# A change to a kernel

A Trainium2 kernel in raw Bass. Each change is traced through the code before it is run; then its result is given, and at the end why.

## The inputs

From the reference program:

~~~python
kernel_name = 'mk_prb_d1_jaxref_r8_866db7'
~~~

The reference program's inputs, by name, type and shape:

~~~text
L0_attn_x: float32 [8, 512, 128]
L0_attn_w_qkv: float32 [128, 3072]
L0_attn_w_out: float32 [1024, 128]
L0_attn_b_out: float32 [128]
L0_attn_logit_scale: float32 [16, 1, 1]
L0_ffn_Wqkv: float32 [6, 128, 3072]
L0_ffn_q_scale: float32 [6, 64]
L0_ffn_k_scale: float32 [6, 64]
L0_ffn_Wo: float32 [6, 1024, 128]
L0_ffn_ln_g: float32 [6, 128]
L0_ffn_ln_b: float32 [6, 128]
L0_ffn_W1: float32 [6, 128, 682]
L0_ffn_b1: float32 [6, 682]
L0_ffn_W2: float32 [6, 341, 128]
L0_ffn_b2: float32 [6, 128]
~~~

## The kernel

This version passes the check below. Parts that the changes do not touch are left out, as marked.

~~~python
from contextlib import ExitStack
import numpy as np
import concourse.bass as bass
from concourse import mybir
P = 128
ALU = mybir.AluOpType
ACT = mybir.ActivationFunctionType
F32 = mybir.dt.float32
I32 = mybir.dt.int32
BF16 = mybir.dt.bfloat16
X = mybir.AxisListType.X
DIM = 128
H, DH = 16, 64
PAIRS = H // 2
INNER = H * DH
WIN = 32
KEYS = 2 * WIN
SEQ = 512
NU = SEQ // P
NW = P // WIN
QK_SCALE = 8.0
MAX_LOG_SCALE = float(np.log(1.0 / 0.01))
NORM_FLOOR = 1e-24
EPS = 1e-5
FH = int(DIM * 4 * 2 / 3)
CH = [P, P, FH - 2 * P]
NC = len(CH)
ONES_ROW = 96
NEG = -1e30
RS = 11
RS_POOL = 12
TILES = H * NU
def build(nc, x_in, consts, a_logit, a_bout, a_wqk, a_wv, a_wo, l_wqk, l_wv, l_wo, l_scale, l_w1, l_w2, l_small, out):
    NB = x_in.shape[0]
    L = l_w1.shape[0]
    NBLK = NB * NU
    x_dram = x_in.rearrange("b (k p) d -> p (b k) d", p=P)
    out_dram = out.rearrange("b (k p) d -> b p k d", p=P)
    with ExitStack() as ctx:
        def sb(name, shape, dt=F32):
            return ctx.enter_context(nc.sbuf_tensor(name, shape, dt))
        credits = {}
        def sem(name, credit=0):
            s = ctx.enter_context(nc.semaphore(name))
            credits[name] = (s, credit)
            return s
        def at(name, n):
            return n + credits[name][1]
# ... lines 49 to 51 left out
        xsT = sb("xsT", [P, WIN + SEQ + 1])
        xdup = sb("xdup", [P, NW, 2, KEYS])
        xw = sb("xw", [P, NU, NW, DIM])
        qk = sb("qk", [P, 2 * INNER])
        sq = sb("sq", [P, 2 * INNER])
        t12 = sb("t12", [P, 4 * INNER])
# ... lines 58 to 74 left out
        onesd = sb("onesd", [P, P])
        ss = sb("ss", [P, 2 * H])
        c15 = sb("c15", [P, 2 * H])
        rn = sb("rn", [P, 2 * H])
        rt = sb("rt", [P, 2 * H])
# ... lines 80 to 84 left out
        st = sb("st", [P, NU, 6])
        agg = sb("agg", [P, NU, 2])
# ... lines 87 to 91 left out
        arn = sb("arn", [P, 2, 2 * H])
        art = sb("art", [P, 2, 2 * H])
        amx = sb("amx", [P, 4])
        anm = sb("anm", [P, 4])
        aden = sb("aden", [P, 4])
        ardn = sb("ardn", [P, 4])
        w1 = sb("w1", [P, 2 * FH])
        w1s = sb("w1s", [P, 2 * FH])
        w2 = sb("w2", [P, NC, DIM])
        sm = sb("sm", [P, 2 + 2 * NC])
        b1s = sb("b1s", [P, 2 * NC])
        fh = sb("fh", [P, 2, NC, SEQ])
        ident = cst[:, 0:P]
# ... lines 105 to 111 left out
        yA = y[:].rearrange("p h c -> p (h c)")
        xnb = pn[:, 0:SEQ]
        xnn = qT[:].rearrange("p h c -> p (h c)")[:, 0:SEQ]
        qkA, sqA = (qk[:], t1), (sq[:], t2)
        qnA = (qn[:], xw[:].rearrange("p u w d -> p (u w d)"))
        xnT = xsT[:, WIN:WIN + SEQ]
        fin = qk[:, 0:SEQ]
        fT = qk[:, SEQ:2 * SEQ]
        fdg = qk[:, 2 * SEQ:3 * SEQ]
        fd = sq[:, 0:SEQ]
        fsq = sq[:, SEQ:2 * SEQ]
        fxn = sq[:, 2 * SEQ:3 * SEQ]
        fg = t12[:, 0:2 * SEQ].rearrange("p (s c) -> p s c", s=2)
        ps = ctx.enter_context(nc.psum_tensor("ps", [P, 8 * 512], F32))
        def bank(n, w=1):
            return ps[:, 512 * n:512 * (n + w)]
        pool0, pool1, pool2, pool3 = bank(0, 2), bank(2, 2), bank(4, 2), bank(6, 2)
        ps_out, ps_x = bank(6), bank(7)
        ps_o = ps[:, 0:DIM]
# ... lines 131 to 210 left out
        l_y1sb = sem("l_y1sb", 2)
        l_o = sem("l_o", 1)
        l_x = sem("l_x", 1)
        f_w = sem("f_w")
        f_b = sem("f_b")
        f_bs = sem("f_bs")
        f_in = sem("f_in")
        f_xt = sem("f_xt", 1)
        f_T = sem("f_T")
        f_mu = sem("f_mu")
        f_d = sem("f_d")
        f_sq = sem("f_sq")
        f_var = sem("f_var")
        f_dg = sem("f_dg")
        f_bc = sem("f_bc")
        f_xn = sem("f_xn", 1)
        f_u = sem("f_u", 1)
        f_g = sem("f_g")
        f_h = sem("f_h", 2)
        f_o = sem("f_o", 2)
        f_x = sem("f_x", 2)
        s_fin = sem("s_fin")
        s_out = sem("s_out")
        def keys(odd, u):
            rows = slice(odd * DH, (odd + 1) * DH)
            return (kpad[rows].rearrange("p (a s) c -> p a s c", s=2)[:, :, odd, WIN + u * P:WIN + (u + 1) * P],
                    pool2[rows].rearrange("p (h c) -> p h c", h=PAIRS))
        DEPTH = 5
        def layer_blocks(eng, l, turn, after_first=None):
            g0 = l * NBLK
            for c in range(-DEPTH, 0):
                turn(g0, 0, c, NBLK)
                if c == -DEPTH and after_first:
                    after_first()
            whole = NB - 2
            with eng.Fori(0, whole) as b:
                for c in range(NU):
                    turn(g0 + b * NU, b * NU, c, NBLK)
            for b in range(whole, NB):
                for c in range(NU):
                    turn(g0 + b * NU, b * NU, c, (NB - b) * NU)
        def stages(c, left):
            return [0 <= c + k < left for k in range(DEPTH + 1)]
        def slot(h):
            return h % 2 * PAIRS + h // 2
        def heads(ap, n):
            return ap.rearrange("p (h d) -> p h d", h=n)
        def newton(pool, done, count, root, half, tmp):
            for step in range(RS_POOL):
                to, a, b, op = ((tmp, root, root, ALU.mult), (tmp, tmp, half, ALU.mult),
                                (tmp, c15[:], tmp, ALU.subtract), (root, root, tmp, ALU.mult))[step % 4]
                if step:
                    pool.wait_ge(done, count * RS_POOL + step)
                nc.gpsimd.tensor_tensor(to, a, b, op).then_inc(done, 1)
        def rsqrt(src, dst, tmp, calls, pre, const):
            steps = [0]
            def link(ins):
                steps[0] += 1
                ins.then_inc(s_rs, 1)
                if steps[0] < RS:
                    nc.vector.wait_ge(s_rs, calls * RS + steps[0])
            link(nc.vector.tensor_scalar(src[1], src[0], const, None, pre))
            v = src[1]
            link(nc.vector.tensor_scalar(dst.bitcast(I32), v.bitcast(I32), -0.5, float(0x5F3759DF), ALU.mult, ALU.add))
            for _ in range(3):
                link(nc.vector.scalar_tensor_tensor(out=tmp, in0=dst, scalar=-0.5, in1=dst, op0=ALU.mult, op1=ALU.mult))
                link(nc.vector.tensor_tensor(tmp, tmp, v, ALU.mult))
                link(nc.vector.scalar_tensor_tensor(out=dst, in0=tmp, scalar=1.5, in1=dst, op0=ALU.add, op1=ALU.mult))
        block = ctx.enter_context(nc.Block())
        @block.sync
        def _(sp):
            for s, credit in credits.values():
                if credit:
                    sp.sem_inc(s, credit)
            sp.dma_start(cst[:], consts[:, 0:P + 2 * KEYS]).then_inc(s_ld, 16)
            sp.dma_start(sc[:], a_logit.partition_broadcast(P)).then_inc(s_ld, 16)
            sp.dma_start(boutb[:], a_bout.partition_broadcast(P)).then_inc(s_ld, 16)
            sp.dma_start(tab[:].rearrange("p a b c d -> p (a b c d)"), consts[:, P + 2 * KEYS:]).then_inc(s_ld, 16)
            for b in range(NB):
                sp.dma_start(acc[:, b * SEQ:(b + 1) * SEQ].rearrange("p (k d) -> p k d", k=NU),
                             x_dram[:, b * NU:(b + 1) * NU, :]).then_inc(s_ld, 16)
            def attention_weights(wqk_dram, wv_dram, wo_dram):
                sp.dma_start(wqk[:], wqk_dram).then_inc(s_wa, 16)
                sp.dma_start(wv[:].rearrange("p h d -> p (h d)"), wv_dram).then_inc(s_wa, 16)
                sp.dma_start(wo[:].rearrange("p h d -> p (h d)"), wo_dram).then_inc(s_wa, 16)
            def layer_row(ap, l):
                return ap[bass.ds(l, 1)].rearrange("a p n -> (a p) n")
            def layer_attention_weights(l):
                attention_weights(layer_row(l_wqk, l), layer_row(l_wv, l), layer_row(l_wo, l))
            def ffn_weights(l):
                sp.dma_start(w1[:], layer_row(l_w1, l)).then_inc(s_wf, 16)
                sp.dma_start(w2[:].rearrange("p c d -> p (c d)"), layer_row(l_w2, l)).then_inc(s_wf, 16)
                sp.dma_start(sm[:], layer_row(l_small, l)).then_inc(s_wf, 16)
                sp.dma_start(qks[:].rearrange("p a d -> p (a d)"),
                             l_scale[bass.ds(l, 1)].rearrange("a n -> (a n)").partition_broadcast(P)).then_inc(s_wqs, 16)
            attention_weights(a_wqk, a_wv, a_wo)
            ffn_weights(0)
            sp.wait_ge(a_pj, 2 * NBLK)
            sp.wait_ge(s_m, 1)
            layer_attention_weights(0)
            if L > 1:
                with sp.Fori(1, L) as l:
                    sp.wait_ge(l_pk, at("l_pk", l * NBLK))
                    layer_attention_weights(l)
                    sp.wait_ge(f_x, at("f_x", l * NB))
                    ffn_weights(l)
            with sp.Fori(0, NB) as b:
                sp.wait_ge(s_fin, b + 1)
                sp.dma_start(out_dram[bass.ds(b, 1)].rearrange("b p k d -> p (b k) d"),
                             x[:, bass.ds(b * SEQ, SEQ)].rearrange("p (k d) -> p k d", k=NU)).then_inc(s_out, 16)
            sp.wait_ge(s_out, 16 * NB)
        @block.gpsimd
        def _(pool):
            nc.gpsimd.memset(onesd[:], 1.0 / DIM).then_inc(s_avg, 1)
            nc.gpsimd.memset(c15[:], 1.5).then_inc(s_avg, 1)
            pool.wait_ge(s_avg, 2)
            with pool.Fori(0, NB) as b:
                pool.wait_ge(a_xn, b + 1)
                nc.gpsimd.tensor_copy(x[:, bass.ds(b * SEQ, SEQ)], xnn).then_inc(a_xcp, 1)
                for u in range(NU):
                    g = b * NU + u
                    pool.wait_ge(a_gs, g + 1)
                    newton(pool, a_rs, g, arn[:, u % 2], ass[:, u % 2], art[:, u % 2])
            pool.wait_ge(a_acc, at("a_acc", NB))
            nc.gpsimd.memset(xsT[:], 0.0).then_inc(s_zero, 1)
            nc.gpsimd.memset(kpad[:], 0.0).then_inc(s_zero, 1)
            def turn(g, lb, c, left):
                has = stages(c, left)
                if has[3]:
                    n = c + 3
                    pool.wait_ge(l_rq, at("l_rq", g + (n + 1)))
                    nc.gpsimd.tensor_tensor(t1[:, 0:INNER], t1[:, 0:INNER], t2[:, 0:INNER], ALU.add).then_inc(l_rotq, 1)
                if has[1]:
                    n = c + 1
                    pool.wait_ge(l_rd, g + (n + 1))
                    pool.wait_ge(l_pt, at("l_pt", g + n))
                    nc.gpsimd.tensor_tensor(heads(pn[:], H), heads(es[:], H),
                                            rden[:].unsqueeze(2).to_broadcast([P, H, KEYS]), ALU.mult).then_inc(l_p, 1)
                if has[3]:
                    n = c + 3
                    pool.wait_ge(l_rk, at("l_rk", g + (n + 1)))
                    nc.gpsimd.tensor_tensor(t1[:, INNER:2 * INNER], t1[:, INNER:2 * INNER], t2[:, INNER:2 * INNER],
                                            ALU.add).then_inc(l_rotk, 1)
                    pool.wait_ge(l_gs, g + (n + 1))
                    newton(pool, l_rs, g + n, rn[:], ss[:], rt[:])
            with pool.Fori(0, L) as l:
                layer_blocks(pool, l, turn)
        @block.scalar
        def _(act):
            act.wait_ge(s_ld, 16 * (4 + NB))
            act.activation(identb[:], ident, ACT.Copy).then_inc(s_mask, 1)
            for m in range(2):
                act.activation(mask[:, m], cst[:, P + m * KEYS:P + (m + 1) * KEYS].unsqueeze(1)
                               .to_broadcast([P, H // 2, KEYS]), ACT.Copy).then_inc(s_mask, 1)
            act.wait_ge(s_sc, 1)
            act.activation(sc[:], sc[:], ACT.Exp).then_inc(s_sc, 1)
            act.wait_ge(s_sc, 2)
            def copy_tokens(b):
                act.wait_ge(a_xt, b + 1)
                act.activation(xnT, ps_x, ACT.Copy).then_inc(a_xtsb, 1)
# ... lines 371 to 415 left out
            def windows(u):
                a = xsT[:, u * P:u * P + KEYS]
                return bass.AP(a.tensor, a.offset, [list(a.ap[0]), [WIN, NW], [1, KEYS]])
            def copy_y(odd, src):
                return act.activation(y[:].rearrange("p (a s) (w q) -> p s w a q", s=2, w=NW)[:, odd],
                                      src.rearrange("p (w a q) -> p w a q", w=NW, a=PAIRS), ACT.Copy)
            def turn(g, lb, c, left):
# ... lines 423 to 428 left out
                if has[2]:
                    n = c + 2
                    act.wait_ge(l_tq, g + (n + 1))
                    act.wait_ge(l_s, at("l_s", g + n))
                    act.activation(qT[:].rearrange("p h c -> p (h c)"), pool0, ACT.Copy).then_inc(l_qT, 1)
                    act.wait_ge(l_tk, at("l_tk", g + (n + 1)))
                    act.activation(*keys(0, n % NU), ACT.Copy)
                    act.activation(*keys(1, n % NU), ACT.Copy).then_inc(l_kT, 1)
                if has[5]:
                    n = c + 5
                    act.wait_ge(l_xt, at("l_xt", g + (n - 1)))
                    act.activation(xin[:, n % 2], x[:, bass.ds((lb + n) * DIM, DIM)], ACT.Copy).then_inc(l_xin, 1)
                if has[1]:
                    n = c + 1
                    act.wait_ge(l_pt, at("l_pt", g + (n + 1)))
                    act.wait_ge(l_y, at("l_y", g + n))
                    act.activation(pT[:].rearrange("p h c -> p (h c)"), pool2, ACT.Copy).then_inc(l_pT, 1)
                if has[4]:
                    n = c + 4
                    act.wait_ge(l_xw, at("l_xw", g + (n + 1)))
                    act.wait_ge(l_y, at("l_y", g + (n - 3)))
                    act.activation(xw[:, n % NU].rearrange("p w d -> p (w d)"), ps_x, ACT.Copy).then_inc(l_xwsb, 1)
                if has[5]:
                    n = c + 5
# ... lines 453 to 456 left out
                    act.activation(xsT[DH:P, WIN + 1 + u * P:WIN + 1 + (u + 1) * P], ps_x[DH:P, 0:P],
                                   ACT.Copy).then_inc(l_xsT, 1)
                    act.wait_ge(l_xsT, g + (n + 1))
                    act.wait_ge(l_xw, at("l_xw", g + n))
# ... lines 461 to 469 left out
                if has[4]:
                    n = c + 4
                    act.wait_ge(l_pq, g + (n + 1))
                    act.wait_ge(l_ss, at("l_ss", g + n))
                    act.activation(sq[:, 0:INNER], pool3, ACT.Square).then_inc(l_sqq, 1)
                if has[2]:
                    n = c + 2
                    act.wait_ge(l_sub, at("l_sub", g + (n + 1)))
                    act.activation(es[:], es[:], ACT.Exp, scale=QK_SCALE).then_inc(l_e, 1)
            def ffn_in(n, b):
                act.wait_ge(f_xt, at("f_xt", n))
                act.activation(fin, x[:, bass.ds(b * SEQ, SEQ)], ACT.Copy).then_inc(f_in, 1)
            def ffn_copy(n):
                act.wait_ge(f_xt, at("f_xt", n + 1))
                act.activation(fT[0:DH, :], bank(0)[0:DH, :], ACT.Copy)
                act.activation(fT[DH:P, 1:SEQ], bank(0)[DH:P, 0:SEQ - 1], ACT.Copy).then_inc(f_T, 1)
            def ffn_square(n):
                act.wait_ge(f_d, n + 1)
                act.activation(fsq, fd, ACT.Square).then_inc(f_sq, 1)
            def ffn_gelu(n, c):
                act.wait_ge(f_u, at("f_u", n * NC + (c + 1)))
                act.wait_ge(f_h, at("f_h", n * NC + (c - 1)))
                act.activation(fg[0:CH[c], c % 2], bank((5, 7, 5)[c])[0:CH[c], :], ACT.Gelu,
                               bias=b1s[0:CH[c], NC + c:NC + c + 1]).then_inc(f_g, 1)
            act.wait_ge(s_zero, 2)
            act.wait_ge(a_xcp, at("a_xcp", NB))
            with act.Fori(0, L) as l:
                act.wait_ge(f_x, at("f_x", l * NB))
                layer_blocks(act, l, turn)
                act.wait_ge(l_x, at("l_x", l * NBLK + NU))
                ffn_in(l * NB, 0)
                act.wait_ge(f_xt, at("f_xt", l * NB + 1))
                act.activation(fT[DH:P, 0:1], xsT[DH:P, 0:1], ACT.Copy)
                ffn_copy(l * NB)
                act.wait_ge(l_x, at("l_x", (l + 1) * NBLK))
                ffn_in(l * NB + 1, 1)
                ffn_square(l * NB)
                ffn_copy(l * NB + 1)
                ffn_in(l * NB + 2, 2)
                act.wait_ge(f_bs, l + 1)
                def ffn_turn(n, b, ahead):
                    ffn_gelu(n, 0)
                    if ahead >= 1:
                        ffn_square(n + 1)
                    ffn_gelu(n, 1)
                    ffn_gelu(n, 2)
                    if ahead >= 2:
                        ffn_copy(n + 2)
                    if ahead >= 3:
                        ffn_in(n + 3, b + 3)
                with act.Fori(0, NB - 3) as b:
                    ffn_turn(l * NB + b, b, 3)
                for ahead in (2, 1, 0):
                    ffn_turn(l * NB + (NB - 1 - ahead), NB - 1 - ahead, ahead)
        @block.vector
        def _(dve):
            def fold(n):
                dve.wait_ge(s_m, n + 1)
                nc.vector.tensor_copy(mh[:].rearrange("p h d -> p (h d)"), bank(2, 4)).then_inc(s_msb, 1)
            dve.wait_ge(s_ld, 16 * (4 + NB))
            nc.vector.tensor_scalar(sc[:], sc[:], MAX_LOG_SCALE, None, ALU.min).then_inc(s_sc, 1)
            nc.vector.memset(fh[DH:P, :, NC - 1], 0.0).then_inc(s_row, 1)
            dve.wait_ge(s_row, 1)
            nc.vector.memset(fh[ONES_ROW:ONES_ROW + 1, :, NC - 1], 1.0).then_inc(s_row, 1)
            fold(0)
            dve.wait_ge(s_sc, 2)
            with dve.Fori(0, NB) as b:
                for u in range(NU):
                    if u == 0:
                        dve.wait_ge(a_mvc, at("a_mvc", b))
                    stat = nc.vector.bn_stats(st[:, u], acc[:, bass.ds(b * SEQ + u * P, P)])
                stat.then_inc(a_st, 1)
                dve.wait_ge(a_st, b + 1)
                nc.vector.memset(rt[:, 0:NU], 0.0)
                for u in range(NU):
                    stat = nc.vector.bn_aggr(agg[:, u], st[:, u])
                stat.then_inc(a_mv, 1)
                dve.wait_ge(a_mv, at("a_mv", b + 1))
                nc.vector.tensor_copy(mv[:, bass.ds(b * NU, NU)], agg[:]).then_inc(a_mvc, 1)
            dve.wait_ge(a_mvc, at("a_mvc", NB))
            rsqrt((mv[:, :, 1], av[:]), rstd[:], artmp[:], 0, ALU.add, EPS)
            dve.wait_ge(s_rs, RS)
            def normalize_tokens(b):
                tokens = acc[:, bass.ds(b * SEQ, SEQ)]
                dve.wait_ge(a_xcp, at("a_xcp", b))
                nc.vector.tensor_tensor(heads(xnn, NU), heads(tokens, NU),
                                        mv[:, bass.ds(b * NU, NU), 0:1].to_broadcast([P, NU, DIM]), ALU.subtract).then_inc(a_dev, 1)
                dve.wait_ge(a_dev, b + 1)
                nc.vector.tensor_tensor(heads(xnn, NU), heads(xnn, NU),
                                        rstd[:, bass.ds(b * NU, NU)].unsqueeze(2).to_broadcast([P, NU, DIM]),
                                        ALU.mult).then_inc(a_xn, 1)
            def attend(b, more):
                tokens = acc[:, bass.ds(b * SEQ, SEQ)]
                def norms(u):
                    g = b * NU + u
                    half = ass[:, u % 2]
                    dve.wait_ge(a_sq, g + 1)
                    nc.vector.tensor_reduce(half, heads(sqA[u % 2], 2 * H), X, ALU.add).then_inc(a_ss, 1)
                    dve.wait_ge(a_ss, g + 1)
                    nc.vector.tensor_scalar(half, half, NORM_FLOOR, 0.5, ALU.max, ALU.mult).then_inc(a_fl, 1)
                    dve.wait_ge(a_fl, g + 1)
                    nc.vector.tensor_scalar(arn[:, u % 2].bitcast(I32), half.bitcast(I32), -0.5,
                                            float(0x5F3759DF - (1 << 22)), ALU.mult, ALU.add).then_inc(a_gs, 1)
                def normalize(u):
                    g, v = b * NU + u, u % 2
                    dve.wait_ge(a_rs, (g + 1) * RS_POOL)
                    dve.wait_ge(a_t, at("a_t", (g - 1) * 2))
                    nc.vector.tensor_tensor(heads(qnA[v], 2 * H), heads(qkA[v], 2 * H),
                                            arn[:, v].unsqueeze(2).to_broadcast([P, 2 * H, DH]), ALU.mult).then_inc(a_qn, 1)
# ... lines 579 to 609 left out
            FIRST = 1
            def scale_tables(l):
                dve.wait_ge(s_wqs, (l + 1) * 16)
                nc.vector.tensor_tensor(tabl[:, 0].rearrange("p b c d -> p b (c d)"), tab[:, 0].rearrange("p b c d -> p b (c d)"),
                                        qks[:].rearrange("p c d -> p (c d)").unsqueeze(1).to_broadcast([P, NU, 2 * DH]),
                                        ALU.mult)
                for lo, hi in ((0, DH // 2), (DH // 2, 0)):
                    t = nc.vector.tensor_tensor(tabl[:, 1, :, :, lo:lo + DH // 2], tab[:, 1, :, :, lo:lo + DH // 2],
                                                qks[:, :, hi:hi + DH // 2].unsqueeze(1).to_broadcast([P, NU, 2, DH // 2]),
                                                ALU.mult)
                t.then_inc(s_tab, 1)
                dve.wait_ge(s_tab, l + 1)
# ... lines 622 to 631 left out
            def turn(g, lb, c, left):
# ... lines 633 to 639 left out
                if has[3]:
# ... lines 641 to 644 left out
                    rotate(1, n, pool1, l_rk)
                    nc.vector.tensor_reduce(ss[:], heads(sq[:], 2 * H), X, ALU.add).then_inc(l_ss, 1)
                    dve.wait_ge(l_ss, at("l_ss", g + (n + 1)))
                    nc.vector.tensor_scalar(ss[:], ss[:], NORM_FLOOR, 0.5, ALU.max, ALU.mult).then_inc(l_fl, 1)
                    dve.wait_ge(l_fl, g + (n + 1))
                    nc.vector.tensor_scalar(rn[:].bitcast(I32), ss[:].bitcast(I32), -0.5, float(0x5F3759DF - (1 << 22)),
                                            ALU.mult, ALU.add).then_inc(l_gs, 1)
                if has[0]:
                    n = c
                    dve.wait_ge(l_o, at("l_o", g + (n + 1)))
                    xb = x[:, bass.ds((lb + n) * DIM, DIM)]
                    nc.vector.tensor_tensor(xb, xb, ps_o, ALU.add).then_inc(l_x, 1)
                if has[2]:
                    n = c + 2
# ... lines 659 to 662 left out
                    nc.vector.tensor_tensor(heads(es[:], H), heads(pool1, H),
                                            mx[:].unsqueeze(2).to_broadcast([P, H, KEYS]), ALU.subtract).then_inc(l_sub, 1)
                if has[3]:
                    n = c + 3
# ... lines 667 to 670 left out
                    nc.vector.tensor_tensor(heads(qn[:], 2 * H), heads(t1, 2 * H),
                                            rn[:].unsqueeze(2).to_broadcast([P, 2 * H, DH]), ALU.mult).then_inc(l_qn, 1)
                if has[4]:
                    n = c + 4
# ... lines 675 to 678 left out
            def ffn_bias(l):
                dve.wait_ge(s_wf, (l + 1) * 48)
                nc.vector.tensor_scalar(w1s[:], w1[:], sm[:, 0:1], None, ALU.mult).then_inc(f_w, 1)
                dve.wait_ge(f_b, l + 1)
                for half in range(2):
                    c0 = half * NC
                    nc.vector.tensor_tensor(b1s[:, c0:c0 + NC - 1], sm[:, 2 + c0:1 + c0 + NC], bank(1)[:, c0:c0 + NC - 1], ALU.add)
                    last = nc.vector.tensor_tensor(b1s[0:CH[-1], c0 + NC - 1:c0 + NC], sm[0:CH[-1], 1 + c0 + NC:2 + c0 + NC],
                                                   bank(1)[0:CH[-1], c0 + NC - 1:c0 + NC], ALU.add)
                last.then_inc(f_bs, 1)
                dve.wait_ge(f_bs, l + 1)
            def ffn_deviation(n):
                dve.wait_ge(f_mu, n + 1)
                dve.wait_ge(f_xn, at("f_xn", n))
                nc.vector.tensor_tensor(fd, fT, bank(1), ALU.subtract).then_inc(f_d, 1)
            def ffn_rstd(n):
                dve.wait_ge(f_var, n + 1)
                rsqrt((bank(2)[:, 0:NU], ss[:, 0:NU]), rn[:, 0:NU], rt[:, 0:NU], n + FIRST, ALU.add, EPS)
                dve.wait_ge(s_rs, (n + (FIRST + 1)) * RS)
                for k in range(NU):
                    dg = nc.vector.tensor_scalar(fdg[:, k * P:(k + 1) * P], ident, rn[:, k:k + 1], float(DIM),
                                                 ALU.mult, ALU.mult)
                dg.then_inc(f_dg, 1)
            def ffn_norm(n):
                dve.wait_ge(f_bc, n + 1)
                dve.wait_ge(f_u, at("f_u", n * NC))
                nc.vector.tensor_tensor(fxn, fd, bank(3), ALU.mult).then_inc(f_xn, 1)
            def ffn_gate(n, parity, c):
                dve.wait_ge(f_g, n * NC + (c + 1))
                if c == 0:
                    dve.wait_ge(f_o, at("f_o", n - 1))
                nc.vector.scalar_tensor_tensor(out=fh[0:CH[c], parity, c], in0=bank((4, 6, 4)[c])[0:CH[c], :],
                                               scalar=b1s[0:CH[c], c:c + 1], in1=fg[0:CH[c], c % 2],
                                               op0=ALU.add, op1=ALU.mult).then_inc(f_h, 1)
            def ffn_add(n, b):
                dve.wait_ge(f_o, at("f_o", n + 1))
                xb = x[:, bass.ds(b * SEQ, SEQ)]
                nc.vector.tensor_tensor(xb, xb, bank(6), ALU.add).then_inc(f_x, 1)
            with dve.Fori(0, L) as l:
                fold(l + 1)
                scale_tables(l)
                layer_blocks(dve, l, turn)
                n0 = l * NB
                ffn_bias(l)
                ffn_deviation(n0)
                ffn_rstd(n0)
                ffn_norm(n0)
                def ffn_turn(b, parity, first=False, last=False):
                    n = l * NB + b
                    if not last:
                        ffn_deviation(n + 1)
                    ffn_gate(n, parity, 0)
                    ffn_gate(n, parity, 1)
                    if not last:
                        ffn_rstd(n + 1)
                    ffn_gate(n, parity, 2)
                    if not last:
                        ffn_norm(n + 1)
                    if not first:
                        ffn_add(n - 1, b - 1)
                ffn_turn(0, 0, first=True)
                with dve.Fori(0, NB // 2 - 1) as pair:
                    ffn_turn(pair * 2 + 1, 1)
                    ffn_turn(pair * 2 + 2, 0)
                ffn_turn(NB - 1, 1, last=True)
                ffn_add(l * NB + (NB - 1), NB - 1)
            dve.wait_ge(f_x, at("f_x", L * NB))
            with dve.Fori(0, NB) as b:
                xb = x[:, bass.ds(b * SEQ, SEQ)]
                nc.vector.tensor_tensor(xb, xb, acc[:, bass.ds(b * SEQ, SEQ)], ALU.add).then_inc(s_fin, 1)
        @block.tensor
        def _(pe):
            def fold(n):
                pe.wait_ge(s_wa, (n + 1) * 48)
                for h in range(H):
                    rows = slice(h % 2 * DH, (h % 2 + 1) * DH)
                    to = slot(h)
                    m = nc.tensor.matmul(bank(2 + to // 4)[:, to % 4 * DIM:(to % 4 + 1) * DIM], wv[rows, h // 2], wo[rows, h // 2],
                                         start=True, stop=True)
                m.then_inc(s_m, 1)
            def project(src, i, pool):
                for s in range(2):
                    m = nc.tensor.matmul(pool[:, s * 512:(s + 1) * 512], src,
                                         wqk[:, i * INNER + s * 512:i * INNER + (s + 1) * 512], start=True, stop=True)
                return m
            def transposes(i, pool, src):
                for a in range(PAIRS):
                    t = nc.tensor.transpose(pool[:, a * P:(a + 1) * P], src[:, i * INNER + a * P:i * INNER + (a + 1) * P], ident)
                return t
# ... lines 768 to 773 left out
            def transpose_tokens(b):
                pe.wait_ge(a_xn, b + 1)
                for u in range(NU):
                    t = nc.tensor.transpose(ps_x[:, u * P:(u + 1) * P], xnn[:, u * P:(u + 1) * P], ident)
                t.then_inc(a_xt, 1)
            def attend(b, more):
                pe.wait_ge(a_xtsb, b + 1)
                for u in range(NU + 2):
# ... lines 782 to 793 left out
                def scores(n):
                    h, qb = n // NU, n % NU
                    rows = slice(h % 2 * DH, (h % 2 + 1) * DH)
                    if n >= 3:
                        pe.wait_ge(a_e, b * TILES + (n - 2))
                    nc.tensor.matmul(bank(sbank[n % 3]), qTA[rows, h // 2, qb * P:(qb + 1) * P], kTA[rows, h // 2, :],
                                     start=True, stop=True).then_inc(a_s, 1)
# ... lines 801 to 836 left out
            def turn(g, lb, c, left):
# ... lines 838 to 894 left out
                if has[5]:
                    n = c + 5
                    pe.wait_ge(l_xin, g + (n + 1))
                    pe.wait_ge(l_xwsb, at("l_xwsb", g + n))
                    nc.tensor.transpose(ps_x[:, 0:P], xin[:, n % 2], ident).then_inc(l_xt, 1)
                if has[1]:
                    n = c + 1
                    pe.wait_ge(l_pT, g + (n + 1))
                    pe.wait_ge(l_xwsb, at("l_xwsb", g + (n + 1)))
                    pe.wait_ge(l_x, at("l_x", g + n))
                    windows_times(n, (pool2, pool0)).then_inc(l_y, 1)
                if has[4]:
# ... lines 907 to 920 left out
            def windows_times(n, pools):
                for w in range(NW):
                    for odd in range(2):
                        rows = slice(odd * KEYS, (odd + 1) * KEYS)
                        m = nc.tensor.matmul(pools[odd][:, w * PAIRS * WIN:(w + 1) * PAIRS * WIN], xw[rows, n % NU, w],
                                             pT[rows, :, w * WIN:(w + 1) * WIN], start=True, stop=True)
                return m
            def ffn_transpose(n):
                pe.wait_ge(f_in, n + 1)
                for k in range(NU):
                    t = nc.tensor.transpose(bank(0)[:, k * P:(k + 1) * P], fin[:, k * P:(k + 1) * P], ident)
                t.then_inc(f_xt, 1)
            def ffn_mean(n):
                pe.wait_ge(f_T, n + 1)
                nc.tensor.matmul(bank(1), onesd[:], fT, start=True, stop=True).then_inc(f_mu, 1)
            def ffn_variance(n):
                pe.wait_ge(f_sq, n + 1)
                for k in range(NU):
                    m = nc.tensor.matmul(bank(2)[:, k:k + 1], fsq[:, k * P:(k + 1) * P], onesd[:, 0:1], start=True, stop=True)
                m.then_inc(f_var, 1)
            def ffn_spread(n):
                pe.wait_ge(f_dg, n + 1)
                nc.tensor.matmul(bank(3), onesd[:], fdg, start=True, stop=True).then_inc(f_bc, 1)
            def ffn_up(n, c):
                if c == 0:
                    pe.wait_ge(f_xn, at("f_xn", n + 1))
                elif c == 1:
                    pe.wait_ge(f_x, at("f_x", n - 1))
                else:
                    pe.wait_ge(f_h, at("f_h", n * NC + 1))
                for half in range(2):
                    m = nc.tensor.matmul(bank((4, 6, 4)[c] + half)[0:CH[c], :],
                                         w1s[:, half * FH + c * P:half * FH + c * P + CH[c]], fxn, start=True, stop=True)
                m.then_inc(f_u, 1)
            def ffn_down(n, parity, done):
                pe.wait_ge(f_h, at("f_h", done))
                for k in range(NU):
                    for c in range(NC):
                        rows = P if c < NC - 1 else ONES_ROW + 1
                        m = nc.tensor.matmul(bank(6)[:, k * DIM:(k + 1) * DIM], fh[0:rows, parity, c, k * P:(k + 1) * P],
                                             w2[0:rows, c], start=(c == 0), stop=(c == NC - 1))
                m.then_inc(f_o, 1)
            with pe.Fori(0, L) as l:
                fold(l + 1)
                layer_blocks(pe, l, turn, after_first=lambda: pe.wait_ge(s_msb, l + 2))
                pe.wait_ge(l_x, at("l_x", (l + 1) * NBLK))
                ffn_transpose(l * NB)
                pe.wait_ge(s_wf, (l + 1) * 48)
                pe.wait_ge(f_w, l + 1)
                for half in range(2):
                    for c in range(NC):
                        col = half * NC + c
                        m = nc.tensor.matmul(bank(1)[0:CH[c], col:col + 1],
                                             w1[:, half * FH + c * P:half * FH + c * P + CH[c]], sm[:, 1:2], start=True, stop=True)
                m.then_inc(f_b, 1)
                pe.wait_ge(f_bs, l + 1)
                ffn_mean(l * NB)
                ffn_transpose(l * NB + 1)
                ffn_variance(l * NB)
                ffn_spread(l * NB)
                def ffn_turn(b, parity, ahead, first=False):
                    n = l * NB + b
                    ffn_up(n, 0)
                    if ahead >= 1:
                        ffn_mean(n + 1)
                    ffn_up(n, 1)
                    if ahead >= 1:
                        ffn_variance(n + 1)
                    ffn_up(n, 2)
                    if ahead >= 2:
                        ffn_transpose(n + 2)
                    if not first:
                        ffn_down(n - 1, 1 - parity, n * NC + 2)
                    if ahead >= 1:
                        ffn_spread(n + 1)
                ffn_turn(0, 0, 2, first=True)
                with pe.Fori(0, NB // 2 - 2) as pair:
                    ffn_turn(pair * 2 + 1, 1, 2)
                    ffn_turn(pair * 2 + 2, 0, 2)
                ffn_turn(NB - 3, 1, 2)
                ffn_turn(NB - 2, 0, 1)
                ffn_turn(NB - 1, 1, 0)
                pe.wait_ge(f_x, at("f_x", l * NB + (NB - 1)))
                ffn_down(l * NB + (NB - 1), 1, (l + 1) * NB * NC)
def constants():
    q = np.arange(P)[:, None]
    key = np.arange(KEYS)[None, :]
    inside = (q % WIN <= key) & (key <= q % WIN + WIN)
    first = inside & ((q >= WIN) | (key >= WIN))
    masks = [np.where(m, 0.0, NEG) for m in (first, inside)]
    half = np.arange(0, DH, 2, dtype=np.float32)
    inv_freq = (np.float32(1.0) / np.float32(10000.0) ** (half / np.float32(DH))).astype(np.float32)
    t = np.arange(SEQ, dtype=np.float32)
    freqs = t[:, None] * inv_freq[None, :]
    freqs = np.concatenate([freqs, freqs], -1)
    base = (half + np.float32(0.4 * DH)) / np.float32(1.4 * DH)
    scale = base[None, :] ** ((t - SEQ // 2) / np.float32(WIN // 2))[:, None]
    scale = np.concatenate([scale, scale], -1)
    sign = np.where(np.arange(DH) < DH // 2, -1.0, 1.0)
    cos, sin = np.cos(freqs), np.sin(freqs) * sign
    tables = np.stack([np.stack([cos * scale, cos / scale], 1), np.stack([sin * scale, sin / scale], 1)])
    tables = tables.reshape(2, NU, P, 2, DH).transpose(2, 0, 1, 3, 4).reshape(P, -1)
    return np.ascontiguousarray(np.concatenate([np.eye(P)] + masks + [tables], 1).astype(np.float32))
def pairs_of_heads(w):
    lead = w.shape[:-2]
    n = w.shape[-1]
    w = w.reshape(*lead, PAIRS, P, n)
    return np.ascontiguousarray(np.moveaxis(w, -3, -2)).reshape(*lead, P, PAIRS * n)
def kernel(**inputs):
# ... lines 1030 to 1034 left out
    L = wqkv.shape[0]
# ... lines 1036 to 1042 left out
    for half in range(2):
# ... lines 1044 to 1064 left out
    aps = {k: nc.dram_tensor(f"in_{k}", v.shape, F32, kind="ExternalInput").ap() for k, v in arrays.items()}
    out = nc.dram_tensor("out_0_dram", x_in.shape, F32, kind="ExternalOutput").ap()
# ... lines 1067 to 1070 left out
~~~

## The check

Each version is built for the chip and then run in the instruction-level simulator with its race detector on. The run must end, and the outputs must be finite and agree with the reference within bounds. A version can fail by a data race, a semaphore race, a deadlock, NaN or inf, wrong values, a read of memory that it has not written, or a refusal by the build. The simulator fills memory that was never written with NaN and refuses most reads of bytes that still belong to an earlier tile.

## Change 1, to the kernel above

~~~diff
--- before.py
+++ after.py
@@ -95,6 +95,7 @@
         anm = sb("anm", [P, 4])
         aden = sb("aden", [P, 4])
         ardn = sb("ardn", [P, 4])
+        xsh = sb("xsh", [P, 2, NU, DIM])
         w1 = sb("w1", [P, 2 * FH])
         w1s = sb("w1s", [P, 2 * FH])
         w2 = sb("w2", [P, NC, DIM])
@@ -115,13 +116,9 @@
         qkA, sqA = (qk[:], t1), (sq[:], t2)
         qnA = (qn[:], xw[:].rearrange("p u w d -> p (u w d)"))
         xnT = xsT[:, WIN:WIN + SEQ]
-        fin = qk[:, 0:SEQ]
-        fT = qk[:, SEQ:2 * SEQ]
-        fdg = qk[:, 2 * SEQ:3 * SEQ]
-        fd = sq[:, 0:SEQ]
-        fsq = sq[:, SEQ:2 * SEQ]
+        fnt = sq[:, 0:SEQ]
         fxn = sq[:, 2 * SEQ:3 * SEQ]
-        fg = t12[:, 0:2 * SEQ].rearrange("p (s c) -> p s c", s=2)
+        fg = t12[:, 0:NC * SEQ].rearrange("p (s c) -> p s c", s=NC)
         ps = ctx.enter_context(nc.psum_tensor("ps", [P, 8 * 512], F32))
         def bank(n, w=1):
             return ps[:, 512 * n:512 * (n + w)]
@@ -214,19 +211,16 @@
         f_w = sem("f_w")
         f_b = sem("f_b")
         f_bs = sem("f_bs")
-        f_in = sem("f_in")
-        f_xt = sem("f_xt", 1)
-        f_T = sem("f_T")
-        f_mu = sem("f_mu")
-        f_d = sem("f_d")
-        f_sq = sem("f_sq")
-        f_var = sem("f_var")
-        f_dg = sem("f_dg")
-        f_bc = sem("f_bc")
+        f_zero = sem("f_zero")
+        f_ld = (sem("f_ld0"), sem("f_ld1"))
+        f_st = sem("f_st")
+        f_mv = sem("f_mv")
         f_xn = sem("f_xn", 1)
+        f_xt = sem("f_xt")
+        f_T = sem("f_T", 1)
         f_u = sem("f_u", 1)
         f_g = sem("f_g")
-        f_h = sem("f_h", 2)
+        f_h = sem("f_h", 3)
         f_o = sem("f_o", 2)
         f_x = sem("f_x", 2)
         s_fin = sem("s_fin")
@@ -308,12 +302,28 @@
             sp.wait_ge(a_pj, 2 * NBLK)
             sp.wait_ge(s_m, 1)
             layer_attention_weights(0)
+            def shifted_tokens(l):
+                def load(b, slot):
+                    rows = x[:, bass.ds(b * SEQ, SEQ)].rearrange("p (k d) -> p k d", k=NU)
+                    sp.dma_start(xsh[:, slot, :, 0:DH], rows[:, :, 0:DH]).then_inc(f_ld[slot], 16)
+                    sp.dma_start(xsh[1:P, slot, :, DH:DIM], rows[0:P - 1, :, DH:DIM]).then_inc(f_ld[slot], 16)
+                    sp.dma_start(xsh[0:1, slot, 1:NU, DH:DIM], rows[P - 1:P, 0:NU - 1, DH:DIM]).then_inc(f_ld[slot], 16)
+                for b in range(2):
+                    sp.wait_ge(l_x, at("l_x", l * NBLK + (b + 1) * NU))
+                    load(b, b)
+                with sp.Fori(1, NB // 2) as pair:
+                    for slot in range(2):
+                        sp.wait_ge(f_xn, at("f_xn", l * NB + pair * 2 + (slot - 1)))
+                        load(pair * 2 + slot, slot)
+            sp.wait_ge(f_zero, 1)
             if L > 1:
                 with sp.Fori(1, L) as l:
                     sp.wait_ge(l_pk, at("l_pk", l * NBLK))
                     layer_attention_weights(l)
+                    shifted_tokens(l - 1)
                     sp.wait_ge(f_x, at("f_x", l * NB))
                     ffn_weights(l)
+            shifted_tokens(L - 1)
             with sp.Fori(0, NB) as b:
                 sp.wait_ge(s_fin, b + 1)
                 sp.dma_start(out_dram[bass.ds(b, 1)].rearrange("b p k d -> p (b k) d"),
@@ -476,51 +486,30 @@
                     n = c + 2
                     act.wait_ge(l_sub, at("l_sub", g + (n + 1)))
                     act.activation(es[:], es[:], ACT.Exp, scale=QK_SCALE).then_inc(l_e, 1)
-            def ffn_in(n, b):
-                act.wait_ge(f_xt, at("f_xt", n))
-                act.activation(fin, x[:, bass.ds(b * SEQ, SEQ)], ACT.Copy).then_inc(f_in, 1)
             def ffn_copy(n):
-                act.wait_ge(f_xt, at("f_xt", n + 1))
-                act.activation(fT[0:DH, :], bank(0)[0:DH, :], ACT.Copy)
-                act.activation(fT[DH:P, 1:SEQ], bank(0)[DH:P, 0:SEQ - 1], ACT.Copy).then_inc(f_T, 1)
-            def ffn_square(n):
-                act.wait_ge(f_d, n + 1)
-                act.activation(fsq, fd, ACT.Square).then_inc(f_sq, 1)
+                act.wait_ge(f_xt, n + 1)
+                act.activation(fxn, bank(0), ACT.Copy).then_inc(f_T, 1)
             def ffn_gelu(n, c):
                 act.wait_ge(f_u, at("f_u", n * NC + (c + 1)))
-                act.wait_ge(f_h, at("f_h", n * NC + (c - 1)))
-                act.activation(fg[0:CH[c], c % 2], bank((5, 7, 5)[c])[0:CH[c], :], ACT.Gelu,
+                act.wait_ge(f_h, at("f_h", (n - 1) * NC + (c + 1)))
+                act.activation(fg[0:CH[c], c], bank((5, 7, 3)[c])[0:CH[c], :], ACT.Gelu,
                                bias=b1s[0:CH[c], NC + c:NC + c + 1]).then_inc(f_g, 1)
             act.wait_ge(s_zero, 2)
             act.wait_ge(a_xcp, at("a_xcp", NB))
             with act.Fori(0, L) as l:
                 act.wait_ge(f_x, at("f_x", l * NB))
                 layer_blocks(act, l, turn)
-                act.wait_ge(l_x, at("l_x", l * NBLK + NU))
-                ffn_in(l * NB, 0)
-                act.wait_ge(f_xt, at("f_xt", l * NB + 1))
-                act.activation(fT[DH:P, 0:1], xsT[DH:P, 0:1], ACT.Copy)
                 ffn_copy(l * NB)
-                act.wait_ge(l_x, at("l_x", (l + 1) * NBLK))
-                ffn_in(l * NB + 1, 1)
-                ffn_square(l * NB)
-                ffn_copy(l * NB + 1)
-                ffn_in(l * NB + 2, 2)
                 act.wait_ge(f_bs, l + 1)
-                def ffn_turn(n, b, ahead):
+                def ffn_turn(n, more):
                     ffn_gelu(n, 0)
-                    if ahead >= 1:
-                        ffn_square(n + 1)
                     ffn_gelu(n, 1)
                     ffn_gelu(n, 2)
-                    if ahead >= 2:
-                        ffn_copy(n + 2)
-                    if ahead >= 3:
-                        ffn_in(n + 3, b + 3)
-                with act.Fori(0, NB - 3) as b:
-                    ffn_turn(l * NB + b, b, 3)
-                for ahead in (2, 1, 0):
-                    ffn_turn(l * NB + (NB - 1 - ahead), NB - 1 - ahead, ahead)
+                    if more:
+                        ffn_copy(n + 1)
+                with act.Fori(0, NB - 1) as b:
+                    ffn_turn(l * NB + b, True)
+                ffn_turn(l * NB + (NB - 1), False)
         @block.vector
         def _(dve):
             def fold(n):
@@ -528,6 +517,7 @@
                 nc.vector.tensor_copy(mh[:].rearrange("p h d -> p (h d)"), bank(2, 4)).then_inc(s_msb, 1)
             dve.wait_ge(s_ld, 16 * (4 + NB))
             nc.vector.tensor_scalar(sc[:], sc[:], MAX_LOG_SCALE, None, ALU.min).then_inc(s_sc, 1)
+            nc.vector.memset(xsh[0:1, :, 0, DH:DIM], 0.0).then_inc(f_zero, 1)
             nc.vector.memset(fh[DH:P, :, NC - 1], 0.0).then_inc(s_row, 1)
             dve.wait_ge(s_row, 1)
             nc.vector.memset(fh[ONES_ROW:ONES_ROW + 1, :, NC - 1], 1.0).then_inc(s_row, 1)
@@ -687,60 +677,54 @@
                                                    bank(1)[0:CH[-1], c0 + NC - 1:c0 + NC], ALU.add)
                 last.then_inc(f_bs, 1)
                 dve.wait_ge(f_bs, l + 1)
-            def ffn_deviation(n):
-                dve.wait_ge(f_mu, n + 1)
-                dve.wait_ge(f_xn, at("f_xn", n))
-                nc.vector.tensor_tensor(fd, fT, bank(1), ALU.subtract).then_inc(f_d, 1)
-            def ffn_rstd(n):
-                dve.wait_ge(f_var, n + 1)
-                rsqrt((bank(2)[:, 0:NU], ss[:, 0:NU]), rn[:, 0:NU], rt[:, 0:NU], n + FIRST, ALU.add, EPS)
+            def ffn_norm(n, slot, use):
+                dve.wait_ge(f_ld[slot], (use + 1) * 48)
+                for k in range(NU):
+                    stat = nc.vector.bn_stats(st[:, k], xsh[:, slot, k])
+                stat.then_inc(f_st, 1)
+                dve.wait_ge(f_st, n + 1)
+                nc.vector.memset(rt[:, 0:NU], 0.0)
+                for k in range(NU):
+                    stat = nc.vector.bn_aggr(agg[:, k], st[:, k])
+                stat.then_inc(f_mv, 1)
+                dve.wait_ge(f_mv, n + 1)
+                rsqrt((agg[:, :, 1], ss[:, 0:NU]), rn[:, 0:NU], rt[:, 0:NU], n + FIRST, ALU.add, EPS)
                 dve.wait_ge(s_rs, (n + (FIRST + 1)) * RS)
+                dve.wait_ge(f_T, at("f_T", n))
                 for k in range(NU):
-                    dg = nc.vector.tensor_scalar(fdg[:, k * P:(k + 1) * P], ident, rn[:, k:k + 1], float(DIM),
-                                                 ALU.mult, ALU.mult)
-                dg.then_inc(f_dg, 1)
-            def ffn_norm(n):
-                dve.wait_ge(f_bc, n + 1)
-                dve.wait_ge(f_u, at("f_u", n * NC))
-                nc.vector.tensor_tensor(fxn, fd, bank(3), ALU.mult).then_inc(f_xn, 1)
+                    norm = nc.vector.tensor_scalar(fnt[:, k * P:(k + 1) * P], xsh[:, slot, k], agg[:, k, 0:1], rn[:, k:k + 1],
+                                                   ALU.subtract, ALU.mult)
+                norm.then_inc(f_xn, 1)
             def ffn_gate(n, parity, c):
                 dve.wait_ge(f_g, n * NC + (c + 1))
                 if c == 0:
                     dve.wait_ge(f_o, at("f_o", n - 1))
-                nc.vector.scalar_tensor_tensor(out=fh[0:CH[c], parity, c], in0=bank((4, 6, 4)[c])[0:CH[c], :],
-                                               scalar=b1s[0:CH[c], c:c + 1], in1=fg[0:CH[c], c % 2],
+                nc.vector.scalar_tensor_tensor(out=fh[0:CH[c], parity, c], in0=bank((4, 6, 2)[c])[0:CH[c], :],
+                                               scalar=b1s[0:CH[c], c:c + 1], in1=fg[0:CH[c], c],
                                                op0=ALU.add, op1=ALU.mult).then_inc(f_h, 1)
             def ffn_add(n, b):
                 dve.wait_ge(f_o, at("f_o", n + 1))
                 xb = x[:, bass.ds(b * SEQ, SEQ)]
-                nc.vector.tensor_tensor(xb, xb, bank(6), ALU.add).then_inc(f_x, 1)
+                nc.vector.tensor_tensor(xb, xb, bank(1), ALU.add).then_inc(f_x, 1)
             with dve.Fori(0, L) as l:
                 fold(l + 1)
                 scale_tables(l)
                 layer_blocks(dve, l, turn)
-                n0 = l * NB
+                ffn_norm(l * NB, 0, l * (NB // 2))
                 ffn_bias(l)
-                ffn_deviation(n0)
-                ffn_rstd(n0)
-                ffn_norm(n0)
-                def ffn_turn(b, parity, first=False, last=False):
+                def ffn_turn(b, parity, use, first=False, last=False):
                     n = l * NB + b
                     if not last:
-                        ffn_deviation(n + 1)
-                    ffn_gate(n, parity, 0)
-                    ffn_gate(n, parity, 1)
-                    if not last:
-                        ffn_rstd(n + 1)
-                    ffn_gate(n, parity, 2)
-                    if not last:
-                        ffn_norm(n + 1)
+                        ffn_norm(n + 1, 1 - parity, l * (NB // 2) + use)
+                    for c in range(NC):
+                        ffn_gate(n, parity, c)
                     if not first:
                         ffn_add(n - 1, b - 1)
-                ffn_turn(0, 0, first=True)
+                ffn_turn(0, 0, 0, first=True)
                 with dve.Fori(0, NB // 2 - 1) as pair:
-                    ffn_turn(pair * 2 + 1, 1)
-                    ffn_turn(pair * 2 + 2, 0)
-                ffn_turn(NB - 1, 1, last=True)
+                    ffn_turn(pair * 2 + 1, 1, pair + 1)
+                    ffn_turn(pair * 2 + 2, 0, pair + 1)
+                ffn_turn(NB - 1, 1, 0, last=True)
                 ffn_add(l * NB + (NB - 1), NB - 1)
             dve.wait_ge(f_x, at("f_x", L * NB))
             with dve.Fori(0, NB) as b:
@@ -926,45 +910,31 @@
                                              pT[rows, :, w * WIN:(w + 1) * WIN], start=True, stop=True)
                 return m
             def ffn_transpose(n):
-                pe.wait_ge(f_in, n + 1)
+                pe.wait_ge(f_xn, at("f_xn", n + 1))
                 for k in range(NU):
-                    t = nc.tensor.transpose(bank(0)[:, k * P:(k + 1) * P], fin[:, k * P:(k + 1) * P], ident)
+                    t = nc.tensor.transpose(bank(0)[:, k * P:(k + 1) * P], fnt[:, k * P:(k + 1) * P], ident)
                 t.then_inc(f_xt, 1)
-            def ffn_mean(n):
-                pe.wait_ge(f_T, n + 1)
-                nc.tensor.matmul(bank(1), onesd[:], fT, start=True, stop=True).then_inc(f_mu, 1)
-            def ffn_variance(n):
-                pe.wait_ge(f_sq, n + 1)
-                for k in range(NU):
-                    m = nc.tensor.matmul(bank(2)[:, k:k + 1], fsq[:, k * P:(k + 1) * P], onesd[:, 0:1], start=True, stop=True)
-                m.then_inc(f_var, 1)
-            def ffn_spread(n):
-                pe.wait_ge(f_dg, n + 1)
-                nc.tensor.matmul(bank(3), onesd[:], fdg, start=True, stop=True).then_inc(f_bc, 1)
             def ffn_up(n, c):
                 if c == 0:
-                    pe.wait_ge(f_xn, at("f_xn", n + 1))
-                elif c == 1:
-                    pe.wait_ge(f_x, at("f_x", n - 1))
-                else:
-                    pe.wait_ge(f_h, at("f_h", n * NC + 1))
+                    pe.wait_ge(f_T, at("f_T", n + 1))
+                pe.wait_ge(f_h, at("f_h", (n - 1) * NC + (c + 1)))
                 for half in range(2):
-                    m = nc.tensor.matmul(bank((4, 6, 4)[c] + half)[0:CH[c], :],
+                    m = nc.tensor.matmul(bank((4, 6, 2)[c] + half)[0:CH[c], :],
                                          w1s[:, half * FH + c * P:half * FH + c * P + CH[c]], fxn, start=True, stop=True)
                 m.then_inc(f_u, 1)
             def ffn_down(n, parity, done):
                 pe.wait_ge(f_h, at("f_h", done))
+                pe.wait_ge(f_x, at("f_x", n))
                 for k in range(NU):
                     for c in range(NC):
                         rows = P if c < NC - 1 else ONES_ROW + 1
-                        m = nc.tensor.matmul(bank(6)[:, k * DIM:(k + 1) * DIM], fh[0:rows, parity, c, k * P:(k + 1) * P],
+                        m = nc.tensor.matmul(bank(1)[:, k * DIM:(k + 1) * DIM], fh[0:rows, parity, c, k * P:(k + 1) * P],
                                              w2[0:rows, c], start=(c == 0), stop=(c == NC - 1))
                 m.then_inc(f_o, 1)
             with pe.Fori(0, L) as l:
                 fold(l + 1)
                 layer_blocks(pe, l, turn, after_first=lambda: pe.wait_ge(s_msb, l + 2))
                 pe.wait_ge(l_x, at("l_x", (l + 1) * NBLK))
-                ffn_transpose(l * NB)
                 pe.wait_ge(s_wf, (l + 1) * 48)
                 pe.wait_ge(f_w, l + 1)
                 for half in range(2):
@@ -973,34 +943,21 @@
                         m = nc.tensor.matmul(bank(1)[0:CH[c], col:col + 1],
                                              w1[:, half * FH + c * P:half * FH + c * P + CH[c]], sm[:, 1:2], start=True, stop=True)
                 m.then_inc(f_b, 1)
+                ffn_transpose(l * NB)
                 pe.wait_ge(f_bs, l + 1)
-                ffn_mean(l * NB)
-                ffn_transpose(l * NB + 1)
-                ffn_variance(l * NB)
-                ffn_spread(l * NB)
-                def ffn_turn(b, parity, ahead, first=False):
+                def ffn_turn(b, parity, first=False, last=False):
                     n = l * NB + b
-                    ffn_up(n, 0)
-                    if ahead >= 1:
-                        ffn_mean(n + 1)
-                    ffn_up(n, 1)
-                    if ahead >= 1:
-                        ffn_variance(n + 1)
-                    ffn_up(n, 2)
-                    if ahead >= 2:
-                        ffn_transpose(n + 2)
+                    for c in range(NC):
+                        ffn_up(n, c)
+                    if not last:
+                        ffn_transpose(n + 1)
                     if not first:
-                        ffn_down(n - 1, 1 - parity, n * NC + 2)
-                    if ahead >= 1:
-                        ffn_spread(n + 1)
-                ffn_turn(0, 0, 2, first=True)
-                with pe.Fori(0, NB // 2 - 2) as pair:
-                    ffn_turn(pair * 2 + 1, 1, 2)
-                    ffn_turn(pair * 2 + 2, 0, 2)
-                ffn_turn(NB - 3, 1, 2)
-                ffn_turn(NB - 2, 0, 1)
-                ffn_turn(NB - 1, 1, 0)
-                pe.wait_ge(f_x, at("f_x", l * NB + (NB - 1)))
+                        ffn_down(n - 1, 1 - parity, n * NC)
+                ffn_turn(0, 0, first=True)
+                with pe.Fori(0, NB // 2 - 1) as pair:
+                    ffn_turn(pair * 2 + 1, 1)
+                    ffn_turn(pair * 2 + 2, 0)
+                ffn_turn(NB - 1, 1, last=True)
                 ffn_down(l * NB + (NB - 1), 1, (l + 1) * NB * NC)
 def constants():
     q = np.arange(P)[:, None]
~~~

### Trace

1. The hunks, in order.
   - Adds SBUF tensor `xsh` [P, 2, NU, DIM].
   - Drops the `fin`, `fT`, `fdg`, `fd`, `fsq` views. `fnt` is `sq[:, 0:512]`, `fxn` stays `sq[:, 1024:1536]`, and `fg` grows to three 512-column chunks of `t12`.
   - Semaphores: nine removed or redefined, with `f_zero`, `f_ld0/1`, `f_st`, `f_mv`, `f_xt` (credit 0), `f_T` (credit 1) in their place. `f_h` credit becomes 3.
   - SP: `shifted_tokens` loads `xsh` from `x` with three DMAs per batch, 48 per use.
   - ACT: `ffn_copy` bank 0 to `fxn`. Gelu reads banks 5, 7, 3.
   - DVE: memset of `xsh` row 0; `ffn_norm` with bn_stats; gate banks 4, 6, 2; add from bank 1.
   - PE: transpose of `fnt` to bank 0; up into 4/5, 6/7, 2/3; down into bank 1.

2. Bytes of `xsh`: who writes each? The first DMA fills columns 0:64 of all partitions. The second fills partitions 1..127, columns 64:128, all k. The third fills partition 0, k=1..3, columns 64:128. What remains is partition 0, k=0, columns 64:128, in both slots: exactly `memset(xsh[0:1, :, 0, DH:DIM], 0.0)`. The regions are disjoint and `sp.wait_ge(f_zero, 1)` precedes every load. No later DMA touches the zero row. Every byte is written before the first bn_stats.

3. Is the shift right? Token is k*128+p. Partition p takes p-1 with the same k, and partition 0 of block k takes partition 127 of block k-1: `rows[P - 1:P, 0:NU - 1]` into `1:NU`. The former code put bank 0 columns 0:511 at 1:512 for features 64..127, which is the same shift, with column 0 from `xsT`, which Pool zero-filled. Blocking goes through free dims only and partitions come from dim 0, so the mis-addressing in the Trainium skill's DMA page does not arise.

4. Load timing. For b=0 and 1, SP waits `l_x` at l*NBLK+4 and +8 blocks. For b=2 (pair 1, slot 0) the wait is f_xn value l*NB+1+credit 1, so l*NB+1 norms: norm 0 is done, slot 0 is free. For b=3: norm 1 done. The last, b=NB-1: norm NB-3 done. Could load b=2 read `x` before its attention add? DVE runs all of `layer_blocks` before `ffn_norm(l*NB)`, and f_xn above l*NB comes only after that norm, whose later instructions followed waits on f_st and f_mv; the adds are finished. Does `ffn_add` overwrite `x` while a load reads it? `ffn_add(n)` comes after norm n on DVE, which waited the whole 48. In the next layer, load 0 waits `l_x` of that layer, after the last norm on DVE. Closed.

5. Counts on `f_ld`. Norm 0 waits use 0, slot 0: (l*NB/2+1)*48. Turn 0 calls norm 1, slot 1, use 0. Pair p: turn 2p+1 calls norm 2p+2, slot 0, use p+1; turn 2p+2 calls norm 2p+3, slot 1, use p+1. The last pair, p=NB/2-2, reaches norm NB-1. The Trainium skill's DMA page warns that two DMAs sharing a semaphore can fill each other's counts. Here the wait asks for all three, and the next use of that slot starts only after the norm that consumed the previous 48. No partial count can satisfy it.

6. DVE chain inside `ffn_norm`. The bn_stats results are behind `f_st`, bn_aggr behind `f_mv`, and each rsqrt link behind `s_rs`. `memset(rt)` precedes the bn_aggr that raises f_mv, so it ends before `tmp` is written. `agg` and `rn` of the previous norm are read by tensor_scalar; the next norm waits f_st, raised by a later instruction of the same FIFO engine, before rewriting them. `calls = n + FIRST` keeps the old s_rs numbering, one call per n. The two pointer scalars `agg[:, k, 0:1]` and `rn[:, k:k+1]` are both fp32 and so have the same dtype, as the Vector page requires. Numerically (x-mean)*rstd matches the old fd times spread rstd.

7. `fnt` reuse. Norm m waits `at("f_T", m)` = m+1 with credit 1, so copies 0..m-1 are done, and copy m-1 needed transpose m-1. It is free. Before the first norm of a layer, `sq` held attention squares; DVE's own reduce consumed them behind its Square waits (some are left out, in turn). In the next layer ACT rewrites `sq` only after `wait_ge(f_x, ...)` for every add, hence all transposes and ups.

8. `fxn` reuse. Copy n+1 waits f_xt n+2, raised by transpose n+1, which PE issues after the three ups of n; ACT also waited their f_u for gelu. Matmuls complete in program order by the TensorE page. Bank 0: transpose n+1 stands after `ffn_up(n, 0)`, whose wait f_T n+2 means copy n has read the bank. The first transpose of a layer stands behind `l_x` for all blocks, the last reader of `ps_o`.

9. Up banks and `fg`. Wait on f_h has value (n-1)*3+c+1+3 = 3n+c+1, so 3n+c-2 gates: through gate (n-1, c). For n=0, c=0 that is 1 against credit 3: passes, as do c=1 and c=2. For n=1, c=2: value 6, three gates, so (0,2) done. Gelu uses the same wait, so `fg[:, c]` is free. Gate c reads bank 4, 6 or 2 after f_g, and the gelu of its twin bank came before. On first use, banks 2..7 held attention data. PE waited f_bs and f_T; DVE reaches f_bs and ACT reaches the copy only after `layer_blocks`, so neither engine still reads them. `fg` takes 1536 of 4096 columns of `t12`; attention users of it are ordered before DVE's norm.

10. Bank 1. PE bias columns are read by DVE before f_bs, which PE waits before any down. Down n waits f_x value n+2, that is, adds 0..n-1. Down n-1 needs n*3 gates and gets them from value 3n+3. After the layer the last add reads bank 1 while PE folds into banks 2..5. Could PE rewrite bank 1 first? Turn c=-5 has only stage 5 true, and its transpose needs `l_xin`, which ACT gives only after f_x for all adds; `after_first` also waits s_msb. Closed. Fold into 2..5 follows the last down, which waited for all gates.

11. Deadlock trial. DVE: norm 0, w1s, wait f_b. PE: wait f_w, bias matmuls, transpose 0, wait f_bs. ACT: copy 0. Turn 0: DVE norm 1 needs f_ld1 and copy 0; PE ups, then transpose 1 needs norm 1; DVE gates; ACT copy 1. Middle turn n: gate 0 needs downs 0..n-2, and down n-2 sits in PE turn n-1 after transpose n, needing norm n, already issued in DVE turn n-1. Add n-1 needs down n-1, which needs transpose n+1 (norm n+1, first in DVE turn n) and gates through n-1. Last turn skips the norm and the transpose symmetrically. SP: the l_pk wait does not depend on the FFN of the same layer, and then loads 0, 1 and the rest proceed before the f_x wait. No cycle.

12. Space: `xsh` adds 2*4*128*4 = 4096 bytes per partition, with no tensor removed. The total cannot be formed, since several allocations are left out; it stays an open risk. Semaphores: seven new against nine gone.

13. Forecast: no ordering, count or value fault emerges. The riskiest new access is the SP read of `x` and overwrite of an `xsh` slot, closed by `sp.wait_ge(f_xn, at("f_xn", l * NB + pair * 2 + (slot - 1)))`. The residual doubt is the unsummable SBUF total and slicing of a register-offset view. A pass is expected.

Verdict before the run: it passes the check (chance of passing: 80 in 100).

### Result

The version passed the check. It also gave the right result on a Trainium2 chip.

## Why change 1 passed

A near version failed with a semaphore race:

~~~text
SemaphoreRace: DVE (I-4867) waits for semaphore $186 f_ld >= 48, which can be met by SP (I-140) (incremented it to 16), SP (I-141) (incremented it to 32), SP (I-142) (incremented it to 48) and also by SP (I-146) (incremented it to 64), SP (I-147) (incremented it to 80), SP (I-148) (incremented it to 96): on hardware the wait may pass after either.
~~~

From that version to this one:

~~~diff
--- before.py
+++ after.py
@@ -213,5 +213,5 @@
         f_bs = sem("f_bs")
         f_zero = sem("f_zero")
-        f_ld = sem("f_ld")
+        f_ld = (sem("f_ld0"), sem("f_ld1"))
         f_st = sem("f_st")
         f_mv = sem("f_mv")
@@ -306,7 +306,7 @@
                 def load(b, slot):
                     rows = x[:, bass.ds(b * SEQ, SEQ)].rearrange("p (k d) -> p k d", k=NU)
-                    sp.dma_start(xsh[:, slot, :, 0:DH], rows[:, :, 0:DH]).then_inc(f_ld, 16)
-                    sp.dma_start(xsh[1:P, slot, :, DH:DIM], rows[0:P - 1, :, DH:DIM]).then_inc(f_ld, 16)
-                    sp.dma_start(xsh[0:1, slot, 1:NU, DH:DIM], rows[P - 1:P, 0:NU - 1, DH:DIM]).then_inc(f_ld, 16)
+                    sp.dma_start(xsh[:, slot, :, 0:DH], rows[:, :, 0:DH]).then_inc(f_ld[slot], 16)
+                    sp.dma_start(xsh[1:P, slot, :, DH:DIM], rows[0:P - 1, :, DH:DIM]).then_inc(f_ld[slot], 16)
+                    sp.dma_start(xsh[0:1, slot, 1:NU, DH:DIM], rows[P - 1:P, 0:NU - 1, DH:DIM]).then_inc(f_ld[slot], 16)
                 for b in range(2):
                     sp.wait_ge(l_x, at("l_x", l * NBLK + (b + 1) * NU))
@@ -678,6 +678,6 @@
                 last.then_inc(f_bs, 1)
                 dve.wait_ge(f_bs, l + 1)
-            def ffn_norm(n, slot):
-                dve.wait_ge(f_ld, (n + 1) * 48)
+            def ffn_norm(n, slot, use):
+                dve.wait_ge(f_ld[slot], (use + 1) * 48)
                 for k in range(NU):
                     stat = nc.vector.bn_stats(st[:, k], xsh[:, slot, k])
@@ -711,19 +711,19 @@
                 scale_tables(l)
                 layer_blocks(dve, l, turn)
-                ffn_norm(l * NB, 0)
+                ffn_norm(l * NB, 0, l * (NB // 2))
                 ffn_bias(l)
-                def ffn_turn(b, parity, first=False, last=False):
+                def ffn_turn(b, parity, use, first=False, last=False):
                     n = l * NB + b
                     if not last:
-                        ffn_norm(n + 1, 1 - parity)
+                        ffn_norm(n + 1, 1 - parity, l * (NB // 2) + use)
                     for c in range(NC):
                         ffn_gate(n, parity, c)
                     if not first:
                         ffn_add(n - 1, b - 1)
-                ffn_turn(0, 0, first=True)
+                ffn_turn(0, 0, 0, first=True)
                 with dve.Fori(0, NB // 2 - 1) as pair:
-                    ffn_turn(pair * 2 + 1, 1)
-                    ffn_turn(pair * 2 + 2, 0)
-                ffn_turn(NB - 1, 1, last=True)
+                    ffn_turn(pair * 2 + 1, 1, pair + 1)
+                    ffn_turn(pair * 2 + 2, 0, pair + 1)
+                ffn_turn(NB - 1, 1, 0, last=True)
                 ffn_add(l * NB + (NB - 1), NB - 1)
             dve.wait_ge(f_x, at("f_x", L * NB))
~~~

The easiest place to break is the count by which DVE learns that an `xsh` slot has landed. SP issues loads 0 and 1 behind `l_x` waits. Nothing makes load 1 wait for the norm of batch 0, so six DMAs can be in flight together.

The near version counted all six on one `f_ld` and waited `(n + 1) * 48`. Its message names I-140 to I-142 (to 16, 32, 48) and I-146 to I-148 (to 64, 80, 96) as able to meet `f_ld >= 48`. These are likely the three DMAs of load 0 and of load 1. Increments from load 1 could fill the count while part of load 0 had not landed.

This version gives each slot its own semaphore through `.then_inc(f_ld[slot], 16)` and waits `(use + 1) * 48`. Slot 0 is refilled within a layer only after `sp.wait_ge(f_xn, ...)`, which follows the norm that used the earlier 48. Across layers the refill waits for the next layer's `l_x`, which DVE raises after its last norm. So at most one load is outstanding per semaphore, and 48 needs all three of its DMAs.

The deciding rule is one semaphore per in-flight slot where a wait counts only one slot's loads. It comes from the Trainium skill's DMA page.

The trace in hindsight. The forecast was right. Step 5 decided it, resting on step 4: each slot has its own count, and the next load of a slot follows the norm that consumed the previous 48. The `use` numbers recount correctly: 0 for norms 0 and 1, then `pair + 1`, up to NB/2 - 1 for norm NB - 1. Steps 7 and 9 relied partly on left-out lines of `turn` for the attention users of `sq`, `t12` and the banks. The simulator pass settles the doubts of steps 12 and 13 for the build: the SBUF total fits, and the sliced view at a register offset is accepted. The separate chip run gave the right result.

To carry over. When several DMAs prefetch into alternating slots, check whether loads of two slots can be in flight together on one semaphore. If so, and a wait counts one slot's loads alone, each slot needs its own count, or the later load must wait until the earlier one has landed, and a refill of a slot must follow the consumer's wait on the previous full count.
